# A change to a kernel

A Trainium2 kernel in Tile. Each change is traced through the code before it is run; then its result is given, and at the end why.

## The inputs

The reference program's inputs, by name, type and shape:

~~~text
x: float32 [512, 512]
src: int32 [16896]
dst: int32 [16896]
edge_type_2: int32 [16896]
L0_gnn_Wq: float32 [512, 512]
L0_gnn_bq: float32 [512]
L0_gnn_Wk: float32 [512, 512]
L0_gnn_bk: float32 [512]
L0_gnn_Wv: float32 [512, 512]
L0_gnn_bv: float32 [512]
L0_gnn_Wo: float32 [512, 512]
L0_gnn_bo: float32 [512]
L0_gnn_W1: float32 [512, 1024]
L0_gnn_b1: float32 [1024]
L0_gnn_W2: float32 [1024, 512]
L0_gnn_b2: float32 [512]
L0_gnn_g1: float32 [512]
L0_gnn_be1: float32 [512]
L0_gnn_g2: float32 [512]
L0_gnn_be2: float32 [512]
L1_gnn_lin_W: float32 [512, 512]
L1_gnn_lin_b: float32 [512]
L1_gnn_lin_a: float32 [512]
L1_gnn_conv_W1: float32 [2, 512, 512]
L1_gnn_conv_b1: float32 [2, 512]
L1_gnn_conv_a: float32 [2]
L1_gnn_conv_W2: float32 [2, 512, 512]
L1_gnn_conv_b2: float32 [2, 512]
L1_gnn_bn_gamma: float32 [2, 512]
L1_gnn_bn_beta: float32 [2, 512]
L2_gnn_W: float32 [512, 512]
L2_gnn_b: float32 [512]
L3_gnn_basis1: float32 [30, 512, 512]
L3_gnn_att1: float32 [2, 30]
L3_gnn_gate_w1: float32 [2, 512, 1]
L3_gnn_root1: float32 [512, 512]
L3_gnn_bias1: float32 [512]
L3_gnn_basis2: float32 [30, 512, 512]
L3_gnn_att2: float32 [2, 30]
L3_gnn_gate_w2: float32 [2, 512, 1]
L3_gnn_root2: float32 [512, 512]
L3_gnn_bias2: float32 [512]
~~~

## The kernel

This version passes the check below.

~~~python
from contextlib import ExitStack
import concourse.bass as bass
import concourse.tile as tile
from concourse import mybir
from concourse.masks import make_identity
from concourse._compat import with_exitstack
F32 = mybir.dt.float32
F16 = mybir.dt.float16
BF16 = mybir.dt.bfloat16
I32 = mybir.dt.int32
F32R = mybir.dt.float32r
AF = mybir.ActivationFunctionType
ALU = mybir.AluOpType
AX = mybir.AxisListType
P = 128
N = 512
D = 512
T = N // P
E = 16896
NCH = E // P
H = 8
HD = D // H
NB = 30
KB = NB * T
RB = 4
G = 16
FEW = 4095
LESS = 2.0 ** -12
MARGIN = 2
SIGNED = (14, 24, 24, 24)
BEHIND = 6
AHEAD = 4
EPS = 1e-5
SLOPE = 0.01
FAR = -1e30
HALF = 1984 * LESS
ROUND = 1.5 * 2.0 ** 23
BQ, BK, B1, CB1, CB2, GAM, BET, GW1, GW2, NCOL = 0, 4, 8, 16, 24, 32, 40, 48, 56, 64
CA, AT1, AT2, NSC = 0, 2, 62, 122
ROWS = ["bv", "bo", "g1", "be1", "b2", "g2", "be2", "lin_b", "lin_a", "l2_b", "bias1", "bias2"]
class Stream:
    def __init__(self, loads, ahead):
        self.loads, self.tiles, self.at, self.ahead = loads, [], 0, ahead
        self.start(ahead)
    def start(self, upto):
        while len(self.tiles) < min(upto, len(self.loads)):
            self.tiles.append(self.loads[len(self.tiles)]())
    def take(self):
        self.at += 1
        self.start(self.at + self.ahead - 1)
        return self.tiles[self.at - 1]
@with_exitstack
def gnn_kernel(ctx: ExitStack, tc: tile.TileContext, out: bass.AP, a: dict):
    nc = tc.nc
    const = ctx.enter_context(tc.tile_pool(name="const", bufs=1))
    small = ctx.enter_context(tc.tile_pool(name="small", bufs=2))
    work = ctx.enter_context(tc.tile_pool(name="work", bufs=1))
    wpool = ctx.enter_context(tc.tile_pool(name="w", bufs=3))
    rpool = ctx.enter_context(tc.tile_pool(name="rows", bufs=5))
    spool = ctx.enter_context(tc.tile_pool(name="sums", bufs=2))
    bpool = ctx.enter_context(tc.tile_pool(name="basis", bufs=AHEAD))
    pbas = ctx.enter_context(tc.tile_pool(name="pbas", bufs=1, space=bass.MemoryType.PSUM))
    edges = ExitStack()
    psum = [edges.enter_context(tc.tile_pool(name="psum", bufs=1, space=bass.MemoryType.PSUM))]
    turn = [["ao", "ao", "ps"], 0]
    def bank(tag):
        return psum[-1].tile([P, 512], F32, tag=tag, name=tag, bufs={"cnt": 2, "ao": 2, "ps": 1, "acc": 4, "pr": 2, "pg": 1}[tag])
    def ps():
        turn[1] += 1
        return bank(turn[0][turn[1] % len(turn[0])])
    def big(tag):
        return work.tile([P, T, 512], F32, tag=tag, name="big" + tag)
    def nat(ap):
        return ap.rearrange("(k p) f -> p k f", p=P)
    ep = edges.enter_context(tc.tile_pool(name="edges", bufs=1))
    op = edges.enter_context(tc.tile_pool(name="onehot", bufs=BEHIND + 1))
    raw = ExitStack()
    rp = raw.enter_context(tc.tile_pool(name="raw", bufs=1))
    idx = rp.tile([P, 3, P], I32, name="idx")
    idx2 = rp.tile([NCH - P, 3, P], I32, name="idx2")
    for i, name in enumerate(("dst", "src", "edge_type_2")):
        nc.sync.dma_start(idx[:, i, :], a[name][0:P * P].rearrange("(c p) -> c p", p=P))
        nc.sync.dma_start(idx2[:, i, :], a[name][P * P:E].rearrange("(c p) -> c p", p=P))
    x = const.tile([P, T, D], F32, name="x")
    for t in range(T):
        nc.scalar.dma_start(x[:, t, :], a["x"][t * P:(t + 1) * P, :])
    ident = const.tile([P, P], F32, name="ident")
    make_identity(nc, ident)
    share = NCH // T
    span = [(max(0, share * t - MARGIN), min(NCH, share * t + share + MARGIN)) for t in range(T)]
    tiles_of = [[t for t in range(T) if span[t][0] <= c < span[t][1]] for c in range(NCH)]
    lim = rp.tile([P, 2, NCH], F32, name="lim")
    for c0 in range(NCH):
        if c0 and tiles_of[c0] == tiles_of[c0 - 1]:
            continue
        c1 = next((c for c in range(c0, NCH) if tiles_of[c] != tiles_of[c0]), NCH)
        nc.gpsimd.memset(lim[:, 0, c0:c1], float(P * tiles_of[c0][0]))
        nc.gpsimd.memset(lim[:, 1, c0:c1], float(P * tiles_of[c0][-1] + P))
    cols = const.tile([P, NCOL], F32, name="cols")
    nc.gpsimd.dma_start(cols, a["cols"])
    scal = const.tile([P, NSC], F32, name="scal")
    nc.gpsimd.dma_start(scal, a["scal"].to_broadcast([P, NSC]))
    it = rp.tile([P, N], I32, name="it")
    nc.gpsimd.iota(it, pattern=[[1, N]], base=0, channel_multiplier=0)
    Bc = [const.tile([P, T, N], F32, name=f"Bc{r}") for r in range(2)]
    zero = ep.tile([P, 512], F16, name="zero")
    nc.gpsimd.memset(zero, 0.0)
    apart = const.tile([P, T, N], BF16, name="apart")
    nc.gpsimd.memset(apart, 1.0)
    def w_load(ap, queue=nc.gpsimd):
        def load():
            t = wpool.tile([P, T, 512], F32, tag="w", name="w")
            queue.dma_start(t, nat(ap))
            return t
        return load
    weights = Stream(
        [w_load(a[n], nc.sync) for n in ("Wq", "Wk", "Wv")] + [w_load(a["Wo"])]
        + [w_load(a["W1"][:, 512 * i:512 * i + 512]) for i in range(2)]
        + [w_load(a["W2"][512 * i:512 * i + 512, :]) for i in range(2)]
        + [w_load(a["lin_WT"])]
        + [w_load(a[n][l]) for l in range(2) for n in ("conv_W1T", "conv_W2T")]
        + [w_load(a[n]) for n in ("l2_W", "root1", "root2")],
        2,
    )
    def row_load(i):
        def load():
            t = rpool.tile([P, 512], F32, tag="row", name="row")
            nc.gpsimd.dma_start(t, a["rows"][i:i + 1, :].to_broadcast([P, 512]))
            return t
        return load
    rows = Stream([row_load(i) for i in range(len(ROWS))], 4)
    def basis_load(l, n, g):
        def load():
            t = bpool.tile([KB, RB, 512], F32, tag="basis", name="basis")
            of = a[f"basis{l + 1}"].rearrange("b (q n j g) o -> (b q) n j g o", q=T, j=4, g=RB)
            nc.sync.dma_start(t, of[:, n, :, g, :])
            return t
        return load
    bases = Stream([basis_load(l, n, g) for l in range(2) for n in range(P // G) for g in range(RB)], 0)
    bases.ahead = AHEAD
    dram = ctx.enter_context(tc.tile_pool(name="dram", bufs=1, space=bass.MemoryType.DRAM))
    summed = [dram.tile([P // G, P, 512], F32, name=f"summed{l}") for l in range(2)]
    wide = [const.tile([P, 64], F32, name=f"wide{l}") for l in range(2)]
    sums = []
    def basis_step(n=1):
        for _ in range(n):
            if bases.at == 2 * P // RB:
                return
            l, at = divmod(bases.at, P // RB)
            t = bases.take()
            n, g = divmod(at, RB)
            if g == 0:
                sums[:] = [pbas.tile([P, 512], F32, tag="bas", name="bas")]
            for j in range(4):
                tc.keep_in_program_order(nc.tensor.matmul(
                    sums[0][32 * j:32 * j + 32, :], lhsT=wide[l][:KB, 24 - 8 * g:56 - 8 * g],
                    rhs=t[:, j, :], start=(g == 0), stop=(g == RB - 1)))
            if g == RB - 1:
                o = spool.tile([P, 512], F32, tag="sums", name="sums")
                nc.scalar.copy(o, sums[0])
                nc.scalar.dma_start(summed[l][n], o)
    def wrel_load(l, r):
        def load():
            t = late.tile([P, T, 512], F32, tag="wrel", name="wrel", bufs=2)
            of = summed[l].rearrange("n (x m) o -> (n x) m o", m=2 * T)
            nc.gpsimd.dma_start(t, of[:, T * r:T * r + T, :])
            return t
        return load
    eps = const.tile([P, 1], F32, name="eps")
    nc.vector.memset(eps, EPS)
    ones = const.tile([P, 1], F32, name="ones")
    nc.vector.memset(ones, 1.0)
    def select():
        vi = rp.tile([P, NB], I32, name="vi")
        nc.gpsimd.iota(vi, pattern=[[-T, NB]], base=0, channel_multiplier=1)
        qi = rp.tile([P, T], I32, name="qi")
        nc.gpsimd.iota(qi, pattern=[[1, T]], base=0, channel_multiplier=0)
        v = rp.tile([P, NB], F32, name="v")
        nc.vector.tensor_copy(v, vi)
        q4 = rp.tile([P, T], F32, name="q4")
        nc.vector.tensor_copy(q4, qi)
        low = rp.tile([P, NB], F32, name="low")
        nc.vector.tensor_scalar(low, v, 0.0, None, op0=ALU.is_ge)
        sel = rp.tile([P, NB], F32, name="sel")
        nc.vector.scalar_tensor_tensor(sel, v, float(T - 1), low, op0=ALU.is_le, op1=ALU.mult)
        pick = rp.tile([P, 5, NB], F32, name="pick")
        nc.vector.tensor_mul(pick[:, 0, :], v, sel)
        att = scal[:, AT1:AT1 + 4 * NB].rearrange("p (x b) -> p x b", b=NB)
        nc.vector.tensor_mul(pick[:, 1:5, :], att, sel[:, None, :].to_broadcast([P, 4, NB]))
        got = rp.tile([P, 5], F32, name="got")
        nc.vector.tensor_reduce(got, pick, AX.X, ALU.add)
        isq = rp.tile([P, T], F32, name="isq")
        nc.vector.tensor_scalar(isq, q4, got[:, 0:1], None, op0=ALU.is_equal)
        for l in range(2):
            nc.gpsimd.memset(wide[l], 0.0)
            for r in range(2):
                at = 1 + 2 * l + r
                nc.vector.tensor_scalar(wide[l][:, 24 + T * r:24 + T * r + T], isq, got[:, at:at + 1], None,
                                        op0=ALU.mult)
    def product(p, pairs):
        for i, (lhsT, rhs) in enumerate(pairs):
            nc.tensor.matmul(p, lhsT=lhsT, rhs=rhs, start=(i == 0), stop=(i == len(pairs) - 1))
    def ts(i):
        return slice(i * P, (i + 1) * P)
    def on(ins):
        return tc.keep_in_program_order(ins)
    def flip(src, s, dst=None):
        p = ps()
        for k in range(T):
            nc.tensor.transpose(p[:, ts(k)], src[:, s, ts(k)], ident)
        p = p.rearrange("q (k n) -> q k n", k=T)
        if dst is None:
            return p
        nc.scalar.copy(dst[:, :, ts(s)], p)
    def stat(name, n=1):
        return small.tile([P, n], F32, name=name, bufs=3)
    def stats(v):
        st = stat("st", 6)
        nc.vector.bn_stats(st, v)
        mv = stat("mv", 2)
        nc.vector.bn_aggr(mv, st)
        sd = stat("sd")
        nc.scalar.activation(sd, mv[:, 1:2], AF.Sqrt, bias=eps)
        rstd = stat("rstd")
        nc.vector.reciprocal(rstd, sd)
        return mv[:, 0:1], rstd
    def norm_relu(to, v):
        mean, rstd = stats(v)
        nm = stat("nm")
        nc.vector.tensor_scalar(nm, mean, rstd, -1.0, op0=ALU.mult, op1=ALU.mult)
        nc.scalar.activation(to, v, AF.Relu, bias=nm, scale=rstd)
    def norm_affine(v, g, b):
        mean, rstd = stats(v)
        nc.vector.scalar_tensor_tensor(v, v, mean, g, op0=ALU.subtract, op1=ALU.mult)
        nc.vector.scalar_tensor_tensor(v, v, rstd, b, op0=ALU.mult, op1=ALU.add)
    far_off = const.tile([P, P], BF16, name="far_off")
    nc.vector.tensor_scalar(far_off, ident, FAR, None, op0=ALU.mult)
    deg = const.tile([P, T], F32, name="deg")
    iot = ep.tile([P, N], F16, name="iot")
    nc.vector.tensor_copy(iot, it)
    key = ep.tile([P, 4, NCH], F32, name="key")
    p = ps()
    pk = p[:, :3 * NCH].rearrange("p (i c) -> p i c", i=3)
    for ix, c0 in ((idx, 0), (idx2, P)):
        n = ix.shape[0]
        kn = rp.tile([n, 3, P], F32, name=f"kn{c0}")
        nc.vector.tensor_copy(kn, ix)
        for i in range(3):
            nc.tensor.transpose(pk[:, i, c0:c0 + n], kn[:, i, :], ident[:n, :n])
    nc.vector.tensor_copy(key[:, 0:2, :], pk[:, 0:2, :])
    nc.vector.tensor_scalar(key[:, 2, :], pk[:, 2, :], 0.0, LESS, op0=ALU.is_equal, op1=ALU.max)
    nc.vector.tensor_scalar(key[:, 3, :], key[:, 1, :], -1.0, 0.5, op0=ALU.mult, op1=ALU.add)
    stray = ep.tile([P, NCH], F32, name="stray")
    flag = const.tile([1, 1], I32, name="flag")
    few = const.tile([1, 1], I32, name="few")
    def look_for_strays():
        over = rp.tile([P, NCH], F32, name="over")
        nc.vector.tensor_tensor(stray, key[:, 0, :], lim[:, 0, :], ALU.is_lt)
        nc.vector.tensor_tensor(over, key[:, 0, :], lim[:, 1, :], ALU.is_ge)
        nc.vector.tensor_add(stray, stray, over)
        some = rp.tile([P, 1], F32, name="some")
        nc.vector.tensor_reduce(some, stray, AX.X, ALU.max)
        p = ps()
        nc.tensor.matmul(p[0:1, 0:1], lhsT=some, rhs=ones, start=True, stop=True)
        nc.vector.tensor_copy(flag, p[0:1, 0:1])
    strayed = dram.tile([2, P, T * N], F32, name="strayed")
    def count_strays():
        far = ep.tile([P, 3, NCH], F32, name="far")
        for r in range(2):
            nc.vector.scalar_tensor_tensor(far[:, r, :], key[:, 0, :], 1.0, stray, op0=ALU.add, op1=ALU.mult)
            kind = small.tile([P, N], F32, name="u")
            nc.vector.tensor_scalar(kind[:, :NCH], key[:, 2, :], 1.0, None, op0=(ALU.is_equal, ALU.not_equal)[r])
            nc.vector.tensor_mul(far[:, r, :], far[:, r, :], kind[:, :NCH])
            nc.vector.memset(Bc[r], 0.0)
        nc.vector.tensor_scalar(far[:, 2, :], key[:, 1, :], 1.0, None, op0=ALU.add)
        nc.vector.tensor_scalar(far, far, -1.0, None, op0=ALU.add)
        with tc.For_i(0, NCH, 1):
            hs = op.tile([P, N], F16, name="hs")
            nc.vector.tensor_scalar(hs, iot, far[:, 2, 0:1], None, op0=ALU.is_equal)
            for t in range(T):
                for r in range(2):
                    hd = op.tile([P, 2 * P], F16, name="hd")
                    nc.vector.tensor_scalar(hd[:, :P], iot[:, ts(t)], far[:, r, 0:1], None, op0=ALU.is_equal)
                    p = bank("ps")
                    nc.tensor.matmul(p, lhsT=hd[:, :P], rhs=hs, start=True, stop=True)
                    nc.vector.tensor_add(Bc[r][:, t, :], Bc[r][:, t, :], p)
            step = small.tile([P, N], F32, name="u")[:, :3 * (NCH - 1)].rearrange("p (i c) -> p i c", i=3)
            nc.vector.tensor_copy(step, far[:, :, 1:])
            nc.vector.tensor_copy(far[:, :, :NCH - 1], step)
        for t in range(T):
            some = small.tile([P, N], F32, name="u")
            nc.vector.tensor_add(some, Bc[0][:, t, :], Bc[1][:, t, :])
            nc.vector.tensor_scalar(apart[:, t, :], some, 0.0, None, op0=ALU.is_equal)
        for r in range(2):
            nc.gpsimd.dma_start(strayed[r], Bc[r].rearrange("p t n -> p (t n)"))
    look_for_strays()
    strays = nc.values_load(flag[0:1, 0:1])
    with tc.If(strays > 0):
        count_strays()
    bases.start(AHEAD)
    made = {}
    made["h"], made["hT"] = big("A"), big("B")
    for t in range(T):
        norm_relu(made["h"][:, t, :], x[:, t, :])
    for t in range(T):
        flip(made["h"], t, made["hT"])
    def project_T(at, tag, name):
        w = weights.take()
        o = made[name] = big(tag)
        for m in range(T):
            p = ps()
            product(p, [(w[:, k, ts(m)], made["hT"][:, k, :]) for k in range(T)])
            nc.scalar.activation(o[:, m, :], p, AF.Identity, bias=cols[:, at + m:at + m + 1])
            yield
    def project_v():
        w = weights.take()
        v = made["v"] = big("E")
        bv = rows.take()
        for t in range(T):
            p = ps()
            for k in range(T):
                on(nc.tensor.matmul(p, lhsT=made["hT"][:, k, ts(t)], rhs=w[:, k, :], start=(k == 0), stop=(k == T - 1)))
            on(nc.vector.tensor_add(v[:, t, :], p, bv))
            yield
    signed = [{c0 + i for i in range(c1 - c0) if (i + 1) * SIGNED[t] // (c1 - c0) > i * SIGNED[t] // (c1 - c0)}
              for t, (c0, c1) in enumerate(span)]
    bank_of = {}
    for t in range(T):
        for c in range(*span[t]):
            bank_of.setdefault(c, 0 if c in signed[t] else 1)
    in_bank = [[[c for c in range(*span[t]) if bank_of[c] == b] for b in range(2)] for t in range(T)]
    assert all(len(cs) <= 31 for pair in in_bank for cs in pair)
    kept = {}
    def rows_of(c, keep=on):
        if c in kept:
            return
        w = P * len(tiles_of[c])
        both = "2" if w > P else ""
        hd = op.tile([P, 2 * P], F16, name="hd", tag="hd" + both, bufs=4 if both else BEHIND + 1)
        keep(nc.vector.tensor_scalar(hd[:, :w], iot[:, P * tiles_of[c][0]:P * tiles_of[c][0] + w], key[:, 0, c:c + 1],
                                     key[:, 2, c:c + 1], op0=ALU.is_equal, op1=ALU.mult))
        hs = op.tile([P, N], F16, name="hs", tag="hs" + both, bufs=4 if both else BEHIND + 1)
        if bank_of[c] == 0:
            keep(nc.scalar.activation(hs, iot, AF.Sign, bias=key[:, 3, c:c + 1]))
        else:
            keep(nc.vector.tensor_scalar(hs, iot, key[:, 1, c:c + 1], None, op0=ALU.is_equal))
        kept[c] = hd, hs
    def count(c, t, cnt, keep=on):
        hd, hs = kept[c] if t < tiles_of[c][-1] else kept.pop(c)
        b = bank_of[c]
        keep(nc.tensor.matmul(cnt[b], lhsT=hd[:, ts(t - tiles_of[c][0])], rhs=hs,
                              start=(c == in_bank[t][b][0]), stop=(c == in_bank[t][b][-1])))
    def counted(t, cnt):
        left = ep.tile([P, N + 1], F32, name="left")
        on(nc.scalar.copy(left[:, 1:], cnt[0]))
        on(nc.scalar.activation(left[:, 0:1], cnt[0][:, N - 1:N], AF.Copy, scale=-1.0))
        on(nc.scalar.copy(Bc[1][:, t, :], cnt[1]))
        on(nc.vector.tensor_sub(Bc[0][:, t, :], cnt[0], left[:, :N]))
        for held in (cnt[1], Bc[0][:, t, :]):
            on(nc.vector.scalar_tensor_tensor(apart[:, t, :], held, 0.0, apart[:, t, :],
                                              op0=ALU.is_equal, op1=ALU.mult))
    def typed(t, rest):
        for b in range(2):
            v, u = Bc[b][:, t, :], rest[b][:, t, :]
            tc.keep_in_program_order(
                nc.vector.tensor_scalar(u, v, (0.5, 1.0)[b], -HALF, op0=ALU.mult, op1=ALU.add))
            nc.vector.tensor_scalar(v, u, ROUND, -ROUND, op0=ALU.add, op1=ALU.add)
            nc.vector.tensor_sub(u, u, v)
        nc.vector.tensor_add(rest[0][:, t, :], rest[0][:, t, :], rest[1][:, t, :])
        nc.vector.tensor_add(Bc[0][:, t, :], Bc[0][:, t, :], Bc[1][:, t, :])
        nc.vector.tensor_scalar(Bc[1][:, t, :], rest[0][:, t, :], 1 / LESS, 2 * HALF / LESS, op0=ALU.mult, op1=ALU.add)
    def transposed(t):
        total = small.tile([P, N], F32, name="u")
        nc.vector.tensor_add(total, Bc[0][:, t, :], Bc[1][:, t, :])
        loops = small.tile([P, N], F32, name="z")
        nc.scalar.activation(loops, total, AF.Copy, accum_out=deg[:, t:t + 1])
        p = ps()
        for s in range(T):
            nc.tensor.transpose(p[:, ts(s)], total[:, ts(s)], ident)
        nc.scalar.copy(Cl[:, :, ts(t)], p.rearrange("p (s n) -> p s n", s=T))
        nc.vector.tensor_add(Cl[:, t, ts(t)], Cl[:, t, ts(t)], ident)
    NH = N // 2
    ao = {}
    pool = []
    def heads():
        for q in range(2):
            for b in range(2):
                for i in range(2):
                    yield 4 * q + 2 * b + i, 2 * q + i, b
    class Block:
        def __init__(self, part, mt):
            self.part, self.mt, self.ns = part, mt, slice(part * NH, (part + 1) * NH)
        def scores(self):
            qT, kT = made["q"], made["k"]
            self.sc = pool[0].tile([P, H, NH], F32, name="sc")
            for q in range(2):
                p = psum[0].tile([P, 2, 2, NH], F32, tag="sc", name="psc", bufs=1)
                for b in range(2):
                    on(nc.tensor.matmul(
                        p[:, b], lhsT=far_off, rhs=apart[:, self.mt, None, self.ns].to_broadcast([P, 2, NH]),
                        start=True, stop=False))
                for i in range(2):
                    for b in range(2):
                        bs = slice(HD * b, HD * b + HD)
                        on(nc.tensor.matmul(p[:, b, i, :], lhsT=kT[bs, 2 * q + i, ts(self.mt)],
                                            rhs=qT[bs, 2 * q + i, self.ns], start=False, stop=(i == 1)))
                on(nc.scalar.copy(self.sc[:, 4 * q:4 * q + 4, :], p.rearrange("p b i n -> p (b i) n")))
        def shift(self):
            sc = self.sc
            half = pool[0].tile([P, H // 2, NH], F32, name="half", bufs=1)
            on(nc.vector.tensor_max(half, sc[:, 0:4, :], sc[:, 4:8, :]))
            on(nc.vector.tensor_max(half[:, 0:2, :], half[:, 0:2, :], half[:, 2:4, :]))
            on(nc.vector.tensor_max(half[:, 0, :], half[:, 0, :], half[:, 1, :]))
            on(nc.vector.tensor_sub(sc, sc, half[:, 0:1, :].to_broadcast([P, H, NH])))
            on(nc.scalar.activation(sc, sc, AF.Exp, scale=HD ** -0.5))
        def sums(self):
            self.total = bank("ps")[:, :NH]
            for j in range(H):
                on(nc.tensor.matmul(self.total, lhsT=ident, rhs=self.sc[:, j, :], start=(j == 0), stop=(j == H - 1)))
        def weigh(self):
            rec = pool[0].tile([P, NH], F32, name="rec", bufs=2)
            on(nc.vector.reciprocal(rec, self.total))
            on(nc.vector.tensor_mul(self.sc, self.sc, rec[:, None, :].to_broadcast([P, H, NH])))
        def values(self):
            part, mt = self.part, self.mt
            if mt == 0:
                ao[part] = [bank(("ao", "cnt")[part]) for _ in range(2)]
                for j in range(2):
                    on(nc.tensor.matmul(ao[part][j], lhsT=zero[:, :P], rhs=zero, start=True, stop=False))
            for s, hp, b in heads():
                on(nc.tensor.matmul(
                    ao[part][hp // 2][HD * b:HD * b + HD, hp % 2 * NH:hp % 2 * NH + NH],
                    lhsT=made["v"][:, mt, (2 * hp + b) * HD:(2 * hp + b + 1) * HD], rhs=self.sc[:, s, :],
                    start=False, stop=False))
            if mt == T - 1:
                for j in range(2):
                    on(nc.tensor.matmul(ao[part][j], lhsT=zero[:, :P], rhs=zero, start=False, stop=True))
                    on(nc.scalar.copy(aoT[:, 2 * j:2 * j + 2, self.ns],
                                      ao[part][j].rearrange("p (i n) -> p i n", i=2)))
    def chain(*gens):
        for g in gens:
            yield from g
    def advance(gen, n=1):
        for _ in range(n):
            next(gen, None)
    proj = chain(project_T(BQ, "C", "q"), project_T(BK, "D", "k"))
    cnt = [bank("cnt") for _ in range(2)]
    for n, c in enumerate(range(*span[0])):
        rows_of(c, lambda ins: ins)
        count(c, 0, cnt, lambda ins: ins)
        if n == 11:
            select()
            raw.close()
            pool.append(edges.enter_context(tc.tile_pool(name="attn", bufs=3)))
        if n % 4 == 3:
            advance(proj)
        if n % 6 == 4 and n > 16:
            basis_step()
    for _ in proj:
        pass
    counted(0, cnt)
    proj_v = project_v()
    advance(proj_v)
    blocks = [Block(part, mt) for part in range(2) for mt in range(T)]
    blocks[0].scores()
    ahead = [(t, c) for t in range(1, T) for c in range(*span[t])]
    for _, c in ahead[:BEHIND]:
        rows_of(c)
    for n, (t, c) in enumerate(ahead):
        at = c - span[t][0]
        if at == 0:
            cnt = [bank("cnt") for _ in range(2)]
        count(c, t, cnt)
        if n + BEHIND < len(ahead):
            rows_of(ahead[n + BEHIND][1])
        if t > 1 and at == 1:
            blocks[t - 2].weigh()
        if at == 8:
            blocks[t - 1].shift()
        if t == 1 and at in (2, 12):
            advance(proj_v)
        if t == 2 and at == 12:
            advance(proj_v)
        if t > 1 and at == 15:
            blocks[t - 2].values()
        if at == 22:
            blocks[t - 1].sums()
        if at in (5, 18, 30):
            basis_step()
        if c == span[t][1] - 1:
            counted(t, cnt)
            basis_step(2)
            blocks[t].scores()
            turn[0] = ["ps"]
    aoT = big("B")
    for j in range(3, 8):
        if j > 3:
            blocks[j - 2].values()
        if j + 1 < len(blocks):
            blocks[j + 1].scores()
        else:
            basis_step(1)
        blocks[j].shift()
        basis_step(1)
        blocks[j - 1].weigh()
        blocks[j].sums()
    blocks[7].weigh()
    blocks[6].values()
    basis_step(2)
    blocks[7].values()
    edges.close()
    psum.append(ctx.enter_context(tc.tile_pool(name="psum2", bufs=1, space=bass.MemoryType.PSUM)))
    turn[0] = ["pr", "pr", "pg"]
    late = ctx.enter_context(tc.tile_pool(name="late", bufs=1))
    Cl = late.tile([P, T, N], F32, name="Cl")
    h = made["h"]
    def rounded(counts, tag):
        r = late.tile([P, T, N], F32R, tag=tag, name=tag)
        for t in range(T):
            nc.gpsimd.tensor_copy(r[:, t, :], counts[:, t, :])
        return counts, r
    def parts(hi, lo):
        return [late.tile([P, T, 512], F32R, tag=t, name=t) if t in "FG" else
                work.tile([P, T, 512], F32R, tag=t, name="big" + t) for t in (hi, lo)]
    def f32(v):
        return v.bitcast(F32)
    def exactly(emit):
        with tc.If(made["few"] > 0) as branch:
            emit(lambda v: v, 1)
        with branch.Else():
            emit(f32, 0)
    def settle(l, h2T, m, xn):
        if l == 0:
            p = flip(h2T, m)
            nc.scalar.copy(xn[0][:, :, ts(m)], p)
            nc.vector.tensor_sub(xn[1][:, :, ts(m)], p, f32(xn[0][:, :, ts(m)]))
        else:
            nc.vector.tensor_add(x[:, :, ts(m)], x[:, :, ts(m)], flip(h2T, m))
    w = weights.take()
    bo, g1, be1 = (rows.take() for _ in range(3))
    h1, h1T = big("C"), big("D")
    for t in range(T):
        p = ps()
        product(p, [(aoT[:, k, ts(t)], w[:, k, :]) for k in range(T)])
        v = h1[:, t, :]
        nc.vector.tensor_add(v, p, bo)
        nc.vector.tensor_add(v, v, h[:, t, :])
        norm_affine(v, g1, be1)
        if t:
            flip(h1, t - 1, h1T)
            basis_step(1)
    rest = [late.tile([P, T, N], F32, tag="wrel", name="rest", bufs=2) for _ in range(2)]
    for t in range(T):
        typed(t, rest)
    strays = nc.values_load(flag[0:1, 0:1], engines=[mybir.EngineType.Pool])
    with tc.If(strays > 0):
        for r in range(2):
            for t in range(T):
                some = late.tile([P, N], F32, name="some")
                nc.gpsimd.dma_start(some, strayed[r, :, t * N:(t + 1) * N])
                nc.gpsimd.tensor_add(Bc[r][:, t, :], Bc[r][:, t, :], some)
    w = [weights.take(), weights.take()]
    ff = [big("E"), big("B")]
    for half in range(2):
        ns = slice(half * NH, (half + 1) * NH)
        for i in range(2):
            for m in range(T):
                p = ps()
                product(p[:, :NH], [(w[i][:, k, ts(m)], h1T[:, k, ns]) for k in range(T)])
                at = B1 + T * i + m
                nc.scalar.activation(ff[i][:, m, ns], p[:, :NH], AF.Relu, bias=cols[:, at:at + 1])
                if half == 0 and i == 0 and m == 2:
                    flip(h1, T - 1, h1T)
            basis_step(1 + i)
    w = [weights.take(), weights.take()]
    b2, g2, be2 = (rows.take() for _ in range(3))
    y, hT = big("A"), big("D")
    for t in range(T):
        p = ps()
        product(p, [(ff[i][:, k, ts(t)], w[i][:, k, :]) for i in range(2) for k in range(T)])
        v = y[:, t, :]
        nc.vector.tensor_add(v, p, b2)
        nc.vector.tensor_add(v, v, h1[:, t, :])
        norm_affine(v, g2, be2)
        nc.vector.tensor_add(x[:, t, :], x[:, t, :], v)
        norm_relu(v, x[:, t, :])
        if t > 1:
            flip(y, t - 2, hT)
        transposed(t)
        basis_step(1)
    high = small.tile([P, T], F32, name="high", bufs=1)
    nc.vector.tensor_scalar(high, deg, float(FEW - 1), None, op0=ALU.is_gt)
    p = ps()
    nc.tensor.matmul(p[0:1, 0:T], lhsT=ones, rhs=high, start=True, stop=True)
    sum4 = small.tile([P, 1], F32, name="sum4", bufs=1)
    nc.vector.tensor_reduce(sum4[0:1, :], p[0:1, 0:T], AX.X, ALU.add)
    nc.vector.tensor_scalar(few, sum4[0:1, :], 0.0, None, op0=ALU.is_equal)
    sd = stat("sd4", T)
    nc.scalar.activation(sd, deg, AF.Sqrt, bias=ones)
    dinv = const.tile([P, T], F32, name="dinv")
    nc.vector.reciprocal(dinv, sd)
    made["few"] = nc.values_load(few[0:1, 0:1], engines=[mybir.EngineType.PE])
    Clx = rounded(Cl, "R0")
    w = weights.take()
    lin_b, lin_a = rows.take(), rows.take()
    xn = parts("C", "F")
    acc = [bank("acc") for _ in range(T)]
    def gather(ks):
        def emit(f, c):
            for k in ks:
                for m in range(T):
                    for i in range(2):
                        nc.tensor.matmul(acc[m], lhsT=f(xn[i][:, k, ts(m)]), rhs=Clx[c][:, k, :],
                                         start=(k == 0 and i == 0), stop=(k == T - 1 and i == 1))
        exactly(emit)
    for t in range(T):
        if t == 3:
            flip(y, 3, hT)
            gather((0,))
        p = ps()
        product(p, [(hT[:, k, ts(t)], w[:, k, :]) for k in range(T)])
        if t == 0:
            flip(y, 2, hT)
        z = small.tile([P, 512], F32, name="z")
        nc.vector.tensor_add(z, p, lin_b)
        u = small.tile([P, 512], F32, name="u")
        nc.vector.scalar_tensor_tensor(u, z, 0.0, lin_a, op0=ALU.min, op1=ALU.mult)
        nc.vector.scalar_tensor_tensor(u, z, 0.0, u, op0=ALU.max, op1=ALU.add)
        nc.scalar.copy(xn[0][:, t, :], u)
        nc.vector.tensor_sub(xn[1][:, t, :], u, f32(xn[0][:, t, :]))
        basis_step(t % 2)
    gather((1, 2, 3))
    for l in range(2):
        aT = big("E")
        if l:
            acc = [bank("acc") for _ in range(T)]
            def emit(f, c):
                for m in range(T):
                    product(acc[m], [(f(xn[i][:, k, ts(m)]), Clx[c][:, k, :]) for k in range(T) for i in range(2)])
            exactly(emit)
        for m in range(T):
            p = acc[m]
            if m % 2:
                nc.vector.tensor_copy(aT[:, m, :], p)
            else:
                nc.scalar.copy(aT[:, m, :], p)
        w = weights.take()
        h1T = big("B")
        for m in range(T):
            p = ps()
            product(p, [(w[:, k, ts(m)], aT[:, k, :]) for k in range(T)])
            at = CB1 + T * l + m
            z = small.tile([P, 512], F32, name="z")
            nc.scalar.activation(z, p, AF.Identity, bias=cols[:, at:at + 1])
            u = small.tile([P, 512], F32, name="u")
            nc.vector.tensor_scalar(u, z, 0.0, scal[:, CA + l:CA + l + 1], op0=ALU.min, op1=ALU.mult)
            nc.vector.scalar_tensor_tensor(h1T[:, m, :], z, 0.0, u, op0=ALU.max, op1=ALU.add)
            basis_step(m % 2)
        w = weights.take()
        h2T = big("D")
        if l == 0:
            xn = parts("A", "G")
        for m in range(T):
            p = ps()
            product(p, [(w[:, k, ts(m)], h1T[:, k, :]) for k in range(T)])
            at = CB2 + T * l + m
            v = h2T[:, m, :]
            nc.scalar.activation(v, p, AF.Identity, bias=cols[:, at:at + 1])
            mean, rstd = stats(v)
            at = T * l + m
            sg = stat("sg")
            nc.vector.tensor_mul(sg, rstd, cols[:, GAM + at:GAM + at + 1])
            off = stat("off")
            nc.vector.tensor_mul(off, mean, sg)
            nc.vector.tensor_sub(off, cols[:, BET + at:BET + at + 1], off)
            nc.scalar.activation(v, v, AF.Relu, bias=off, scale=sg)
            if m > 1:
                settle(l, h2T, m - 2, xn)
            basis_step(m % 2)
        if l == 0:
            settle(l, h2T, 2, xn)
            basis_step(2)
            settle(l, h2T, 3, xn)
        else:
            basis_step(1)
            settle(l, h2T, 2, xn)
            basis_step(2)
            settle(l, h2T, 3, xn)
            basis_step(2)
    h, hT = big("A"), big("B")
    w = weights.take()
    hs = parts("C", "F")
    for t in range(T):
        norm_relu(h[:, t, :], x[:, t, :])
    for t in range(T):
        flip(h, t, hT)
        p = ps()
        product(p, [(hT[:, k, ts(t)], w[:, k, :]) for k in range(T)])
        nc.scalar.activation(hs[0][:, t, :], p, AF.Copy, scale=dinv[:, t:t + 1])
        nc.vector.scalar_tensor_tensor(hs[1][:, t, :], p, dinv[:, t:t + 1], f32(hs[0][:, t, :]),
                                       op0=ALU.mult, op1=ALU.subtract)
        basis_step(t % 2)
    l2_b, bias = rows.take(), rows.take()
    h = big("D")
    for t in range(T):
        p = ps()
        def emit(f, c):
            product(p, [(Clx[c][:, k, ts(t)], f(hs[i][:, k, :])) for k in range(T) for i in range(2)])
        exactly(emit)
        z = small.tile([P, 512], F32, name="z")
        nc.vector.scalar_tensor_tensor(z, p, dinv[:, t:t + 1], l2_b, op0=ALU.mult, op1=ALU.add)
        u = small.tile([P, 512], F32, name="u")
        nc.vector.scalar_tensor_tensor(u, z, SLOPE, z, op0=ALU.mult, op1=ALU.max)
        nc.vector.tensor_add(x[:, t, :], x[:, t, :], u)
        norm_relu(h[:, t, :], x[:, t, :])
        basis_step(t % 2)
    class Layer:
        def __init__(self, l, h, hT):
            self.h, self.hT, self.root = h, hT, weights.take()
            self.gw = cols[:, (GW1, GW2)[l]:(GW1, GW2)[l] + 8]
            self.gates = bank("pg")
            self.out = []
        def look(self, t):
            flip(self.h, t, self.hT)
            product(self.gates[:, 2 * t:2 * t + 2],
                    [(self.hT[:, k, ts(t)], self.gw[:, 2 * k:2 * k + 2]) for k in range(T)])
        def begin(self, t):
            self.out.append(bank("acc"))
            for k in range(T):
                nc.tensor.matmul(self.out[t], lhsT=self.hT[:, k, ts(t)], rhs=self.root[:, k, :],
                                 start=(k == 0), stop=False)
        def messages(self, tg, tu):
            gate = small.tile([P, T, 2], F32, name="gate")
            nc.scalar.activation(gate.rearrange("p t r -> p (t r)"), self.gates[:, :2 * T], AF.Sigmoid)
            g = [parts(*tags) for tags in tg]
            for r in range(2):
                for t in range(T):
                    v, by = self.h[:, t, :], gate[:, t, r:r + 1]
                    nc.scalar.activation(g[r][0][:, t, :], v, AF.Copy, scale=by)
                    nc.vector.scalar_tensor_tensor(g[r][1][:, t, :], v, by, f32(g[r][0][:, t, :]),
                                                   op0=ALU.mult, op1=ALU.subtract)
            self.uT = []
            turn[0] = ["pr", "pr", "pg"]
            for r in range(2):
                o = big(tu[r])
                for m in range(T):
                    p = ps()
                    def emit(f, c):
                        product(p, [(f(g[r][i][:, k, ts(m)]), Bcx[r][c][:, k, :])
                                    for k in range(T) for i in range(2)])
                    exactly(emit)
                    if m % 2:
                        nc.vector.tensor_copy(o[:, m, :], p)
                    else:
                        nc.scalar.copy(o[:, m, :], p)
                self.uT.append(o)
            turn[0] = ["pr"]
        def end(self, t, wrel):
            for r in range(2):
                for k in range(T):
                    nc.tensor.matmul(self.out[t], lhsT=self.uT[r][:, k, ts(t)], rhs=wrel[r][:, k, :],
                                     start=False, stop=(r == 1 and k == T - 1))
            return self.out[t]
    Bcx = [rounded(Bc[0], "R0"), rounded(Bc[1], "R1")]
    turn[0] = ["pr"]
    first = Layer(0, h, big("E"))
    first.look(0)
    first.look(1)
    first.begin(0)
    first.look(2)
    basis_step(1)
    first.look(3)
    for t in range(1, T):
        first.begin(t)
    first.messages(("AB", "GF"), "CD")
    basis_step(2 * P // RB)
    bias2 = rows.take()
    for t in range(T):
        nc.vector.tensor_add(x[:, t, :], x[:, t, :], bias2)
    wrel = [wrel_load(0, r)() for r in range(2)]
    second = Layer(1, big("A"), big("B"))
    for t in range(T):
        p = first.end(t, wrel)
        v = second.h[:, t, :]
        nc.vector.tensor_add(v, p, bias)
        nc.scalar.activation(v, v, AF.Relu)
        if t:
            second.look(t - 1)
        if t > 1:
            second.begin(t - 2)
    second.look(3)
    for t in (2, 3):
        second.begin(t)
    wrel = [wrel_load(1, r)() for r in range(2)]
    second.messages(("EF", "GD"), "CE")
    for t in range(T):
        p = second.end(t, wrel)
        o = small.tile([P, 512], F32, name="u")
        nc.vector.tensor_add(o, p, x[:, t, :])
        nc.sync.dma_start(out[ts(t), :], o)
_WHOLE = {"Wq": "L0_gnn_Wq", "Wk": "L0_gnn_Wk", "Wv": "L0_gnn_Wv", "Wo": "L0_gnn_Wo", "W1": "L0_gnn_W1",
          "W2": "L0_gnn_W2", "l2_W": "L2_gnn_W", "basis1": "L3_gnn_basis1", "basis2": "L3_gnn_basis2",
          "root1": "L3_gnn_root1", "root2": "L3_gnn_root2", "x": "x", "src": "src", "dst": "dst",
          "edge_type_2": "edge_type_2"}
_ROWS = {"bv": "L0_gnn_bv", "bo": "L0_gnn_bo", "g1": "L0_gnn_g1", "be1": "L0_gnn_be1", "b2": "L0_gnn_b2",
         "g2": "L0_gnn_g2", "be2": "L0_gnn_be2", "lin_b": "L1_gnn_lin_b", "lin_a": "L1_gnn_lin_a",
         "l2_b": "L2_gnn_b", "bias1": "L3_gnn_bias1", "bias2": "L3_gnn_bias2"}
_COLS = ["L0_gnn_bq", "L0_gnn_bk", "L0_gnn_b1", "L1_gnn_conv_b1", "L1_gnn_conv_b2", "L1_gnn_bn_gamma",
         "L1_gnn_bn_beta"]
def kernel(**inputs):
    import numpy as np
    import concourse.bacc as bacc
    from concourse.bass_utils import run_bass_kernel_spmd
    i = {k: np.asarray(v) for k, v in inputs.items()}
    laid = {k: i[v] for k, v in _WHOLE.items()}
    laid["lin_WT"] = i["L1_gnn_lin_W"].T
    laid["conv_W1T"] = i["L1_gnn_conv_W1"].transpose(0, 2, 1)
    laid["conv_W2T"] = i["L1_gnn_conv_W2"].transpose(0, 2, 1)
    laid["rows"] = np.stack([i[_ROWS[n]] for n in ROWS])
    over_p = [i[n].reshape(-1, P).T for n in _COLS]
    over_p += [i[f"L3_gnn_gate_w{l}"].reshape(2, T, P).transpose(2, 1, 0).reshape(P, 2 * T) for l in (1, 2)]
    laid["cols"] = np.concatenate(over_p, axis=1)
    laid["scal"] = np.concatenate(
        [i[n].reshape(-1) for n in ("L1_gnn_conv_a", "L3_gnn_att1", "L3_gnn_att2")])[None, :]
    nc = bacc.Bacc("TRN2", target_bir_lowering=False, num_devices=1)
    arrays, args = {}, {}
    for name, v in laid.items():
        v = np.ascontiguousarray(v)
        arrays[f"in_{name}"] = v
        args[name] = nc.dram_tensor(f"in_{name}", v.shape, mybir.dt.from_np(v.dtype), kind="ExternalInput").ap()
    res = nc.dram_tensor("res", (N, D), F32, kind="ExternalOutput").ap()
    with tile.TileContext(nc) as tc:
        gnn_kernel(tc, res, args)
    r = run_bass_kernel_spmd(nc, [arrays], core_ids=[0])
    return r.results[0]["res"]
~~~

## The check

Each version is built for the chip and then run in the instruction-level simulator with its race detector on. The run must end, and the outputs must be finite and agree with the reference within bounds. A version can fail by a data race, a semaphore race, a deadlock, NaN or inf, wrong values, a read of memory that it has not written, or a refusal by the build. The simulator fills memory that was never written with NaN and refuses most reads of bytes that still belong to an earlier tile. Tile gives a tile its slot at its first write; tiles of one tag take their slots in the order in which the code first writes them, while other ready work may be reordered; a deadlock over slots is found when the kernel is built.

## Change 1, to the kernel above

~~~diff
--- before.py
+++ after.py
@@ -27,7 +27,7 @@
 FEW = 4095
 LESS = 2.0 ** -12
 MARGIN = 2
-SIGNED = (14, 24, 24, 24)
+SIGNED = (18, 18, 18, 18)
 BEHIND = 6
 AHEAD = 4
 EPS = 1e-5
@@ -62,9 +62,13 @@
     pbas = ctx.enter_context(tc.tile_pool(name="pbas", bufs=1, space=bass.MemoryType.PSUM))
     edges = ExitStack()
     psum = [edges.enter_context(tc.tile_pool(name="psum", bufs=1, space=bass.MemoryType.PSUM))]
-    turn = [["ao", "ao", "ps"], 0]
+    turn = [["sc", "sc", "ps"], 0]
+    def pair():
+        return psum[0].tile([P, 2, 2, N // 2], F32, tag="sc", name="psc", bufs=2)
     def bank(tag):
-        return psum[-1].tile([P, 512], F32, tag=tag, name=tag, bufs={"cnt": 2, "ao": 2, "ps": 1, "acc": 4, "pr": 2, "pg": 1}[tag])
+        if tag == "sc":
+            return pair()[:, 0].rearrange("p i n -> p (i n)")
+        return psum[-1].tile([P, 512], F32, tag=tag, name=tag, bufs={"ao": 2, "ps": 1, "acc": 4, "pr": 2, "pg": 1}[tag])
     def ps():
         turn[1] += 1
         return bank(turn[0][turn[1] % len(turn[0])])
@@ -309,8 +313,9 @@
         o = made[name] = big(tag)
         for m in range(T):
             p = ps()
-            product(p, [(w[:, k, ts(m)], made["hT"][:, k, :]) for k in range(T)])
-            nc.scalar.activation(o[:, m, :], p, AF.Identity, bias=cols[:, at + m:at + m + 1])
+            for k in range(T):
+                on(nc.tensor.matmul(p, lhsT=w[:, k, ts(m)], rhs=made["hT"][:, k, :], start=(k == 0), stop=(k == T - 1)))
+            on(nc.scalar.activation(o[:, m, :], p, AF.Identity, bias=cols[:, at + m:at + m + 1]))
             yield
     def project_v():
         w = weights.take()
@@ -394,7 +399,7 @@
             qT, kT = made["q"], made["k"]
             self.sc = pool[0].tile([P, H, NH], F32, name="sc")
             for q in range(2):
-                p = psum[0].tile([P, 2, 2, NH], F32, tag="sc", name="psc", bufs=1)
+                p = pair()
                 for b in range(2):
                     on(nc.tensor.matmul(
                         p[:, b], lhsT=far_off, rhs=apart[:, self.mt, None, self.ns].to_broadcast([P, 2, NH]),
@@ -424,7 +429,7 @@
         def values(self):
             part, mt = self.part, self.mt
             if mt == 0:
-                ao[part] = [bank(("ao", "cnt")[part]) for _ in range(2)]
+                ao[part] = [bank("ao") for _ in range(2)]
                 for j in range(2):
                     on(nc.tensor.matmul(ao[part][j], lhsT=zero[:, :P], rhs=zero, start=True, stop=False))
             for s, hp, b in heads():
@@ -443,70 +448,51 @@
     def advance(gen, n=1):
         for _ in range(n):
             next(gen, None)
-    proj = chain(project_T(BQ, "C", "q"), project_T(BK, "D", "k"))
-    cnt = [bank("cnt") for _ in range(2)]
-    for n, c in enumerate(range(*span[0])):
-        rows_of(c, lambda ins: ins)
-        count(c, 0, cnt, lambda ins: ins)
+    proj = chain(project_T(BQ, "C", "q"), project_T(BK, "D", "k"), project_v())
+    blocks = [Block(part, mt) for part in range(2) for mt in range(T)]
+    order = [(t, c) for t in range(T) for c in range(*span[t])]
+    products = (4, 12, 22, 34, 43, 52, 62, 71, 84, 96, 108, 126)
+    groups = (27, 38, 48, 57, 67, 76, 86, 93, 102, 112, 119, 132, 139)
+    begun = {77: lambda: blocks[0].scores(), 84: lambda: blocks[0].shift(), 98: lambda: blocks[1].scores(),
+             104: lambda: blocks[0].sums(), 110: lambda: blocks[1].shift()}
+    loose = lambda ins: ins
+    for n, (t, c) in enumerate(order):
+        at = c - span[t][0]
+        keep = on if n > 10 else loose
+        if at == 0:
+            cnt = [bank("ao") for _ in range(2)]
+        if n == 0:
+            for _, ahead in order[:BEHIND]:
+                rows_of(ahead, keep)
+        count(c, t, cnt, keep)
+        if n + BEHIND < len(order):
+            rows_of(order[n + BEHIND][1], keep)
         if n == 11:
             select()
             raw.close()
-            pool.append(edges.enter_context(tc.tile_pool(name="attn", bufs=3)))
-        if n % 4 == 3:
+            pool.append(edges.enter_context(tc.tile_pool(name="attn", bufs=4)))
+            turn[0] = ["ps"]
+        if c == span[t][1] - 1:
+            counted(t, cnt)
+        if n in products:
             advance(proj)
-        if n % 6 == 4 and n > 16:
+        if n in groups:
             basis_step()
+        begun.get(n, lambda: None)()
     for _ in proj:
         pass
-    counted(0, cnt)
-    proj_v = project_v()
-    advance(proj_v)
-    blocks = [Block(part, mt) for part in range(2) for mt in range(T)]
-    blocks[0].scores()
-    ahead = [(t, c) for t in range(1, T) for c in range(*span[t])]
-    for _, c in ahead[:BEHIND]:
-        rows_of(c)
-    for n, (t, c) in enumerate(ahead):
-        at = c - span[t][0]
-        if at == 0:
-            cnt = [bank("cnt") for _ in range(2)]
-        count(c, t, cnt)
-        if n + BEHIND < len(ahead):
-            rows_of(ahead[n + BEHIND][1])
-        if t > 1 and at == 1:
-            blocks[t - 2].weigh()
-        if at == 8:
-            blocks[t - 1].shift()
-        if t == 1 and at in (2, 12):
-            advance(proj_v)
-        if t == 2 and at == 12:
-            advance(proj_v)
-        if t > 1 and at == 15:
-            blocks[t - 2].values()
-        if at == 22:
-            blocks[t - 1].sums()
-        if at in (5, 18, 30):
-            basis_step()
-        if c == span[t][1] - 1:
-            counted(t, cnt)
-            basis_step(2)
-            blocks[t].scores()
-            turn[0] = ["ps"]
     aoT = big("B")
-    for j in range(3, 8):
-        if j > 3:
-            blocks[j - 2].values()
+    for j, block in enumerate(blocks):
+        block.weigh()
+        if j + 2 < len(blocks):
+            blocks[j + 2].scores()
+        if j:
+            blocks[j - 1].values()
+        basis_step(1 if j + 2 < len(blocks) else 3)
         if j + 1 < len(blocks):
-            blocks[j + 1].scores()
-        else:
-            basis_step(1)
-        blocks[j].shift()
-        basis_step(1)
-        blocks[j - 1].weigh()
-        blocks[j].sums()
-    blocks[7].weigh()
-    blocks[6].values()
-    basis_step(2)
+            blocks[j + 1].sums()
+        if j + 2 < len(blocks):
+            blocks[j + 2].shift()
     blocks[7].values()
     edges.close()
     psum.append(ctx.enter_context(tc.tile_pool(name="psum2", bufs=1, space=bass.MemoryType.PSUM)))
~~~

### Trace

1. The diff in order:
   - `SIGNED` becomes 18 for all four tiles, which moves chunks between the two count banks.
   - `turn` starts as `["sc","sc","ps"]`. `pair()` gives a PSUM tile [P,2,2,256] F32, tag `sc`, bufs 2. The tag `cnt` goes, and `bank("sc")` is a one-bank view of a pair.
   - `project_T` keeps its matmuls and activation in program order.
   - `scores` uses `pair()`, and `values` takes tag `ao` for both parts.
   - The count loops merge into one over `order`, with `products`, `groups` and `begun` at fixed trips. `attn` goes from bufs 3 to bufs 4.
   - The block loop after the counts is rewritten with `scores` two blocks ahead.

2. PSUM space. A pair is 2·2·256·4 = 4096 bytes, or two banks, so `sc` takes four. `ao` takes two, `ps` one and `pbas` one, which makes 8 of 8. `bank("sc")` takes `[:, 0]`, which is 2·256 fp32 = 2048 bytes, exactly one bank. This fits.

3. Do the new count groups keep exact counts? The spans are 0–34, 31–67, 64–100 and 97–131, so their lengths are 35, 37, 37 and 35. With 18 signed and shared chunks keeping their first choice, each bank gets roughly 17 to 20 chunks, below the asserted 31. `start` and `stop` come from `in_bank`, so each group opens and closes once. `counted` takes differences of the sign sums, and column 0 adds the last column, giving twice the count whatever the number of chunks. The values hold.

4. One-hot slots. At n = 0, six rows are made; each trip then counts one and makes the row six ahead, so at most seven are live against `BEHIND + 1` = 7. Chunks 31–34 use `hd2`/`hs2` with four slots. Chunk 31 is made at n = 25 and seen again as order[35] at n = 29, where `if c in kept` returns. The pop comes at its last tile, before 64–67 need the slots. This closes.

5. Is `made["v"]` ready for `values`? `products` has twelve entries. The first eight (4 to 71) finish q and k, and 84, 96, 108 and 126 do v. `blocks[0].scores()` is at 77, after k is complete, and after `counted(1)` at n = 71 has filled `apart` for mt = 0. `blocks[1].scores()` at 98 is also after it. No operand is early.

6. SBUF for the fourth `sc` slot, added in bytes per partition because the total is close.
   - const: x 8192, `Bc` 16384, `apart` 4096, `ident` 512, `scal` 512 padded, `wide` 512, `cols` 256, `far_off` 256, six small tiles 192: 30912.
   - small: `u` and `z` 8192, statistics 768, others 128: 9088.
   - work: five tags of 8192: 40960. w: 24576. rows: 10240. sums: 4096. basis: 4·8192 = 32768.
   - These persistent pools come to 152640.
   - edges: `zero` 1024, `iot` 1024, `key` 2112, `stray` 544, `far` 1600, `left` 2080: 8384.
   - onehot: 7·512 + 7·1024 + 4·512 + 4·1024 = 16896.
   - Before `attn`: 177920.
   - attn with bufs 3: 24576 + `half` 4096 + `rec` 2048 = 30720, total 208640.
   - attn with bufs 4: 38912, total 216832.

7. The Trainium skill's SBUF page gives 224 KiB active less 16 KiB of DMA-descriptor scratch, about 208 KiB or 212992 bytes. The kernel issues DMAs from gpsimd, which use that scratch. The earlier 208640 fits with 4352 to spare, and one more slot needs 8192. The new total exceeds the limit by 3840. As a test of the sum, the later phase is 152640 + `late` (Cl 8192, `wrel` 16384, `some` 2048, R0, R1, F and G 32768 = 59392) = 212032, which is below 212992, in agreement with the passing run.

8. Does anything end early enough to pay the 3840? `raw.close()` comes before `attn` opens, and `raw` is not in the sum. `late` opens only after `edges.close()`. `ep` and `op` belong to `edges` and stay open with `attn`. The small late tiles (`dinv`, `gate`, `sd4`) total far less than 3840. No tile was removed or shrunk. The overflow stands, as far as the skill's "about 208" is exact.

9. The one `ps` bank. At n = 104 `blocks[0].sums()` does `self.total = bank("ps")[:, :NH]`. Its last reader is `nc.vector.reciprocal(rec, self.total)` in `weigh`, now after the whole count loop. At n = 108 `advance(proj)` runs `project_v`, whose `p = ps()` is also `ps`, since `turn[0] = ["ps"]` since n = 11. Can that matmul get the slot? Only after the reciprocal.

10. Can the reciprocal run early? It is kept in order on VectorE behind `counted(3)`, which reads the banks that count matmuls up to n = 143 write. Those matmuls are kept in order on TensorE behind the `project_v` matmuls of n = 108. So the matmul waits for the slot, the slot for the reciprocal, the reciprocal for the counts, and the counts for the matmul. This is a closed cycle on every schedule. The old code placed `weigh` at trip 1 of the next tile, before the next `advance(proj_v)` at trip 12.

11. The rest briefly. In the final loop, blocks j−1, j, j+1 and j+2 are live together, and four `sc` slots are used. `ao` for part 0 is taken after `counted(3)`, and part 1's after part 0's copies at mt = 3; `block.weigh` frees `ps` before the next `sums`. The 13 `groups` calls only pace the basis stream.

12. Two faults remain: the SBUF total of 216832 against 212992, and the `ps` cycle at n = 104 to 108. The cycle is certain from the code alone. The space fault rests on the limit but concerns the `attn` pool opened at n = 11, ahead of the trip where the cycle begins. Both belong to the build. The forecast is that the build most likely refuses the kernel for space, with the slot deadlock as the close alternative.

Verdict before the run: the build refuses it (chance of passing: 3 in 100).

### Result

The version was refused by the build.

~~~text
ValueError: Not enough space for pool "attn" with 38 kb per partition, max_allocated=0 in MemoryType.SB. There was 34.09375 kb per partition left
  Pool allocated at kernel.py:473
  line 819, in kernel: gnn_kernel(tc, res, args)
~~~

## Trying a fix

Step 6 found this: its 38912 bytes are the message's 38 kb for "attn". The 34.09375 kb left is 34912 bytes, 4000 short. One basis slot less frees 8192 and keeps four score slots. The slot cycle of steps 9 and 10 also needs its cure.

~~~diff
--- before.py
+++ after.py
@@ -30,5 +30,5 @@
 SIGNED = (18, 18, 18, 18)
 BEHIND = 6
-AHEAD = 4
+AHEAD = 3
 EPS = 1e-5
 SLOPE = 0.01
@@ -455,5 +455,5 @@
     groups = (27, 38, 48, 57, 67, 76, 86, 93, 102, 112, 119, 132, 139)
     begun = {77: lambda: blocks[0].scores(), 84: lambda: blocks[0].shift(), 98: lambda: blocks[1].scores(),
-             104: lambda: blocks[0].sums(), 110: lambda: blocks[1].shift()}
+             110: lambda: blocks[1].shift(), 130: lambda: blocks[0].sums()}
     loose = lambda ins: ins
     for n, (t, c) in enumerate(order):
~~~

With three basis slots, 42.09375 kb stand against the 38 kb asked. The stream still asks for a load only when the slot it reuses has had its last matmul written. At trip 130 the last `project_v` of 126 is behind, so nothing asks for `ps` before `blocks[0].weigh()`. Four score slots match the final loop. What remains is a fault that the early refusal hid, such as another slot order or the one-bank view of a pair. Chance of passing: 83 in 100.

The patched version passed the check.

The pass confirms that "attn" with four slots fits and that the schedule closes; it was not run on a chip. The patch cures the space fault. It gives up one basis tile loaded ahead, for the whole kernel, and 26 trips of early start for `blocks[0].sums()`. No run tested either edit alone, so that 104 would deadlock stands on the code, not on a run.

## Why change 1 failed

The rule that decides comes from the message: a pool needs its whole size free when it is opened, whatever is closed later. `raw.close()` had already returned its space, while `edges` and `onehot` stay open beside `attn`. Before the change three `sc` slots made the pool 30720 bytes, which left 4192 free, less than one more slot of 8192.

On a chip. The build refuses this version, so no program exists and nothing reaches a chip.

The trace in hindsight. Step 6 decided it, with step 7's limit.

Step 6's "Before `attn`: 177920" against step 7's 212992 gives 35072 left, 160 more than the builder had. So "exceeds the limit by 3840" should be 4000, and "4352 to spare" 4192. The 160 bytes cannot be placed from the printed code.

Step 5 errs in "after `counted(1)` at n = 71 has filled `apart` for mt = 0": `counted(0)` at n = 34 fills it, and `counted(1)` fills mt = 1.

The result settles the space doubt of step 8. The `ps` cycle of steps 9 and 10 follows from the code, but no run showed it.

To carry over. When a change enlarges a pool, by `bufs` or otherwise, look at the opening of that pool and of each pool opened while it stays open. Add up in bytes per partition every pool already open there, taking each tag as its `bufs` times its largest tile, and compare the opening pool's whole size with what remains.
